# Re-timed interleaving in the fused attention and MoE kernel: the lag of the transposed shares, the step clock, and the start and rate of the token-layer stream

A Trainium2 kernel in Tile, reviewed for correctness before it was run.

## The reference

~~~python
import numpy as np
import jax
import jax.numpy as jnp
def _softmax(x, axis=-1):
    return jax.nn.softmax(x, axis=axis)
def _gelu(x):
    return jax.nn.gelu(x, approximate=True)
def _silu(x):
    return jax.nn.silu(x)
def _sigmoid(x):
    return jax.nn.sigmoid(x)
def _layernorm(x, axis=-1, eps=1e-5):
    m = jnp.mean(x, axis=axis, keepdims=True)
    v = jnp.var(x, axis=axis, keepdims=True)
    return (x - m) / jnp.sqrt(v + eps)
def _scatter_add(tgt, idx, src, axis=0):
    return tgt.at[idx].add(src)
def _segment_sum(src, seg, n):
    return jax.ops.segment_sum(src, seg, n)
kernel_name = 'mk_conv_attn_hybrid_d2_conv_nhwc128_90e233'
def setup_inputs(seed: int = 0):
    np.random.seed(seed)
    _w = jnp.asarray
    def _rec_inputs():
        import jax
        import jax.numpy as jnp
        _gk = jax.random.key(seed)
        x = -0.0005207 + 1.001 * jax.random.normal(jax.random.fold_in(_gk, 1), (4, 32, 128, 128), jnp.float32)
        return x
    x = _rec_inputs()
    def _L0_conv_setup():
        import jax, jax.numpy as jnp
        import numpy as np
        R = 2
        key = jax.random.key(seed)
        k1, k2 = jax.random.split(key)
        x = jax.random.normal(k1, (4, 32, 128, 128), dtype=jnp.float32)
        gamma = jax.random.normal(k2, (1,), dtype=jnp.float32)
        return {'x': x, 'gamma': gamma}
    _L0_conv_all = _L0_conv_setup()
    _L0_conv_in = {k: v for k, v in _L0_conv_all.items() if k in ('gamma', )}
    del _L0_conv_all
    def _L1_attn_setup():
        import jax, jax.numpy as jnp
        import numpy as np
        B, N, D = (8, 8192, 128)
        H, KQ = (8, 64)
        key = jax.random.key(seed)
        k1, k2, k3, k4 = jax.random.split(key, 4)
        std = 0.02
        x = jax.random.normal(k1, (B, N, D), dtype=jnp.float32)
        Wk = jax.random.normal(k2, (H, KQ, D), dtype=jnp.float32) * std
        Wq = jax.random.normal(k3, (H, KQ, D), dtype=jnp.float32) * std
        Wv = jax.random.normal(k4, (H, D, D), dtype=jnp.float32) * std
        return {'x': x, 'Wk': Wk, 'Wq': Wq, 'Wv': Wv}
    _L1_attn_all = _L1_attn_setup()
    _L1_attn_in = {k: v for k, v in _L1_attn_all.items() if k in ('Wk', 'Wq', 'Wv', )}
    del _L1_attn_all
    def _L1_ffn_setup():
        import jax, jax.numpy as jnp
        import numpy as np
        B, N, D, C, E, K = (8, 8192, 128, 128, 8, 2)
        key = jax.random.key(seed)
        k0, k1, k2 = jax.random.split(key, 3)
        x = jax.random.normal(k0, (B, N, D), dtype=jnp.float32)
        router_w = jax.random.normal(k1, (D, E), dtype=jnp.float32) * 0.05
        router_b = jnp.zeros((E,), dtype=jnp.float32)
        expert_w = jax.random.normal(k2, (E, D, C), dtype=jnp.float32) * (1.0 / np.sqrt(D))
        expert_b = jnp.zeros((E, C), dtype=jnp.float32)
        return {'x': x, 'router_w': router_w, 'router_b': router_b, 'expert_w': expert_w, 'expert_b': expert_b}
    _L1_ffn_all = _L1_ffn_setup()
    _L1_ffn_in = {k: v for k, v in _L1_ffn_all.items() if k in ('router_w', 'router_b', 'expert_w', 'expert_b', )}
    del _L1_ffn_all
    return {
        "x": x,
        "L0_conv_gamma": _L0_conv_in["gamma"],
        "L1_attn_Wk": _L1_attn_in["Wk"],
        "L1_attn_Wq": _L1_attn_in["Wq"],
        "L1_attn_Wv": _L1_attn_in["Wv"],
        "L1_ffn_router_w": _L1_ffn_in["router_w"],
        "L1_ffn_router_b": _L1_ffn_in["router_b"],
        "L1_ffn_expert_w": _L1_ffn_in["expert_w"],
        "L1_ffn_expert_b": _L1_ffn_in["expert_b"],
    }
def reference(x, L0_conv_gamma, L1_attn_Wk, L1_attn_Wq, L1_attn_Wv, L1_ffn_router_w, L1_ffn_router_b, L1_ffn_expert_w, L1_ffn_expert_b):
    import jax
    import jax.numpy as jnp
    def _L0_conv_ref(x, gamma):
        import jax, jax.numpy as jnp
        import numpy as np
        R = 2
        B, C, H, W = x.shape
        h, w = (H // R, W // R)
        xs = x.reshape(B, C, h, R, w, R).transpose(0, 1, 3, 5, 2, 4).reshape(B, C * R * R, h, w)
        hw = h * w
        q = xs.reshape(B, C * R * R, hw)
        energy = jnp.einsum('bci,bcj->bij', q, q)
        d = jnp.sqrt(jnp.diagonal(energy, axis1=1, axis2=2))
        energy = energy / (d[:, :, None] * d[:, None, :])
        attn = jax.nn.softmax(energy, axis=-1)
        out = jnp.einsum('bcj,bij->bci', q, attn).reshape(B, C * R * R, h, w)
        out = gamma * out + xs
        out = out.reshape(B, C, R, R, h, w).transpose(0, 1, 4, 2, 5, 3).reshape(B, C, H, W)
        return out
    def _L1_attn_ref(x, Wk, Wq, Wv):
        import jax, jax.numpy as jnp
        import numpy as np
        B, N, D = (8, 8192, 128)
        H, KQ = (8, 64)
        K = jnp.einsum('bnd,hkd->bhnk', x, Wk)
        Q = jnp.einsum('bnd,hkd->bhnk', x, Wq)
        V = jnp.einsum('bnd,hed->bhne', x, Wv)
        KtV = jnp.einsum('bhnk,bhne->bhke', K, V)
        out = jnp.einsum('bhnk,bhke->bne', Q, KtV)
        return out
    def _L1_ffn_ref(x, router_w, router_b, expert_w, expert_b):
        import jax, jax.numpy as jnp
        import numpy as np
        B, N, D, C, E, K = (8, 8192, 128, 128, 8, 2)
        router_probs = jax.nn.softmax(x @ router_w + router_b, axis=-1)
        top_p, top_i = jax.lax.top_k(router_probs, K)
        top_p = top_p / jnp.sum(top_p, axis=-1, keepdims=True)
        expert_out = jnp.einsum('bnd,edc->bnec', x, expert_w) + expert_b
        gathered = jnp.take_along_axis(expert_out, top_i[..., None], axis=2)
        return jnp.einsum('bnk,bnkc->bnc', top_p, gathered)
    def _gn(v, G=32, eps=1e-5):
        B_, H_, W_, C_ = v.shape
        g = v.reshape(B_, H_, W_, G, C_ // G)
        m = jnp.mean(g, axis=(1, 2, 4), keepdims=True)
        s = jnp.var(g, axis=(1, 2, 4), keepdims=True)
        return ((g - m) / jnp.sqrt(s + eps)).reshape(v.shape)
    def _ln_c(v, eps=1e-6):
        m = jnp.mean(v, axis=-1, keepdims=True)
        s = jnp.var(v, axis=-1, keepdims=True)
        return (v - m) / jnp.sqrt(s + eps)
    def _ln_t(v, eps=1e-5):
        m = jnp.mean(v, axis=-1, keepdims=True)
        s = jnp.var(v, axis=-1, keepdims=True)
        return (v - m) / jnp.sqrt(s + eps)
    def _to_tokens(v):
        B_, H_, W_, C_ = v.shape
        return v.reshape(B_, H_ * W_, C_)
    def _from_tokens(t, like):
        return t.reshape(like.shape)
    x = _L0_conv_ref(x, L0_conv_gamma)
    t = _to_tokens(x)
    t = t + _L1_attn_ref(_ln_t(t), L1_attn_Wk, L1_attn_Wq, L1_attn_Wv)
    t = t + _L1_ffn_ref(_ln_t(t), L1_ffn_router_w, L1_ffn_router_b, L1_ffn_expert_w, L1_ffn_expert_b)
    x = _from_tokens(t, x)
    return x
~~~

## The kernel before

This version passed the check below.

~~~python
from contextlib import ExitStack
from functools import partial
import concourse.bass as bass
import concourse.tile as tile
from concourse import mybir
from concourse.bass import ts
from concourse.masks import make_identity
from concourse._compat import with_exitstack
F32 = mybir.dt.float32
BF16 = mybir.dt.bfloat16
AF = mybir.ActivationFunctionType
ALU = mybir.AluOpType
AX = mybir.AxisListType
PSUM = bass.MemoryType.PSUM
@with_exitstack
def kernel_body(
    ctx: ExitStack,
    tc: tile.TileContext,
    x: bass.AP,
    gamma: bass.AP,
    wk: bass.AP,
    wq: bass.AP,
    wv: bass.AP,
    router_w: bass.AP,
    router_b: bass.AP,
    expert_w: bass.AP,
    expert_b: bass.AP,
    out: bass.AP,
):
    nc = tc.nc
    P = 128
    B, C, H, W = x.shape
    N = (H // 2) * (W // 2)
    NB = N // P
    CH = 512
    NCH = N // CH
    NJ = CH // P
    HW2 = W // 2
    KT = 32
    S = 32
    NH, KQ, D = wk.shape
    E = router_w.shape[1]
    const = ctx.enter_context(tc.tile_pool(name="const", bufs=1))
    xin = ctx.enter_context(tc.tile_pool(name="xin", bufs=2))
    qpool = ctx.enter_context(tc.tile_pool(name="qpool", bufs=5))
    npool = ctx.enter_context(tc.tile_pool(name="npool", bufs=11))
    big1 = ctx.enter_context(tc.tile_pool(name="big1", bufs=1))
    opool = ctx.enter_context(tc.tile_pool(name="opool", bufs=NCH + 2))
    ppool = ctx.enter_context(tc.tile_pool(name="ppool", bufs=6))
    fpool = ctx.enter_context(tc.tile_pool(name="fpool", bufs=2))
    gpool = ctx.enter_context(tc.tile_pool(name="gpool", bufs=3))
    work = ctx.enter_context(tc.tile_pool(name="work", bufs=2))
    stat = ctx.enter_context(tc.tile_pool(name="stat", bufs=2))
    ps_e = ctx.enter_context(tc.tile_pool(name="ps_e", bufs=2, space=PSUM))
    ps_o = ctx.enter_context(tc.tile_pool(name="ps_o", bufs=1, space=PSUM))
    ps_g = ctx.enter_context(tc.tile_pool(name="ps_g", bufs=1, space=PSUM))
    ps_t = ctx.enter_context(tc.tile_pool(name="ps_t", bufs=2, space=PSUM))
    ps_y = ctx.enter_context(tc.tile_pool(name="ps_y", bufs=2, space=PSUM))
    def psum_t(name):
        return ps_t.tile([P, CH], F32, tag="pt", name=name)
    ident = const.tile([P, P], F32, tag="ident", name="ident")
    make_identity(nc, ident)
    neg_half = const.tile([P, 1], F32, tag="neg_half", name="neg_half")
    nc.gpsimd.memset(neg_half, -0.5)
    rank = const.tile([P, 1, E], F32, tag="rank", name="rank")
    for e in range(E):
        nc.gpsimd.memset(rank[:, :, e : e + 1], float(E - e))
    gam = const.tile([P, 1], F32, tag="gam", name="gam")
    rw_sb = const.tile([P, E], F32, tag="rw", name="rw_sb")
    rb_sb = const.tile([P, 1, E], F32, tag="rb", name="rb_sb")
    ew_sb = const.tile([P, E, D], F32, tag="ew", name="ew_sb")
    ebd = const.tile([P, 4, D], F32, tag="eb", name="ebd")
    nc.vector.memset(ebd, 0.0)
    at_sb = const.tile([P, NH, D], F32, tag="at", name="at_sb")
    wvx = const.tile([P, NH, D + E], F32, tag="wvx", name="wvx")
    matx = const.tile([P, D + 2 * E], F32, tag="matx", name="matx")
    srw = const.tile([P, 1, E], F32, tag="srw", name="srw")
    def pow_neg_half(dst, src):
        nc.gpsimd.tensor_tensor(dst, src, neg_half.to_broadcast(list(src.shape)), ALU.pow)
    def load_weights():
        nc.scalar.dma_start(gam, gamma.partition_broadcast(P))
        nc.scalar.dma_start(rb_sb[:, 0, :], router_b.partition_broadcast(P))
        nc.scalar.dma_start(rw_sb, router_w)
        for j in range(4):
            nc.scalar.dma_start(ebd[E * j : E * j + E, j, :], expert_b)
        nc.scalar.dma_start(ew_sb, expert_w.rearrange("e d c -> d e c"))
    def setup_weights():
        raw = big1.tile([P, 3, NH, D], F32, tag="xn", name="raw_w")
        wk_sb, wq_sb, wv_sb = raw[:KQ, 0], raw[:KQ, 1], raw[:, 2]
        nc.scalar.dma_start(wk_sb, wk.rearrange("h k d -> k h d"))
        nc.scalar.dma_start(wq_sb, wq.rearrange("h k d -> k h d"))
        nc.scalar.dma_start(wv_sb, wv.rearrange("h e d -> e h d"))
        yield
        for g in range(NH // 4):
            pa = psum_t(f"pa_{g}")
            pv = psum_t(f"pv_{g}")
            for j in range(4):
                h = 4 * g + j
                nc.tensor.matmul(pa[:, ts(j, D)], wk_sb[:, h, :], wq_sb[:, h, :], start=True, stop=True)
                nc.tensor.transpose(pv[:, ts(j, D)], wv_sb[:, h, :], ident)
            nc.vector.tensor_copy(at_sb[:, 4 * g : 4 * g + 4, :], pa.rearrange("p (h d) -> p h d", d=D))
            nc.vector.tensor_copy(wvx[:, 4 * g : 4 * g + 4, :D], pv.rearrange("p (h d) -> p h d", d=D))
            yield
        pw = psum_t("pw")
        for h in range(NH):
            nc.tensor.matmul(pw[:, ts(h, E)], wv_sb[:, h, :], rw_sb, start=True, stop=True)
        ones = work.tile([P, P], F32, tag="gT", name="ones")
        nc.vector.memset(ones, 1.0)
        nc.tensor.matmul(pw[:, ts(NH, E)], ones, rw_sb, start=True, stop=True)
        nc.vector.tensor_copy(wvx[:, :, D:], pw[:, : NH * E].rearrange("p (h e) -> p h e", e=E))
        nc.vector.tensor_copy(srw[:, 0, :], pw[:, ts(NH, E)])
        nc.vector.tensor_copy(matx[:, D + E :], rw_sb)
        yield
    def tokens(ap, b):
        return ap[b].rearrange("c (s k r) w -> s r c k w", s=2, r=2)
    def load_tokens(dst, b, k0, nk):
        src = tokens(x, b)
        for s in range(2):
            for r1 in range(2):
                p0 = s * 64 + r1 * 32
                nc.sync.dma_start(dst[p0 : p0 + 32], src[s, r1, :, k0 : k0 + nk, :])
    def prep(b, kc, st):
        xx = xin.tile([P, 8, HW2, 2], F32, tag="xx", name=f"xx_{b}_{kc}")
        load_tokens(xx.rearrange("p k w r -> p k (w r)"), b, 8 * kc, 8)
        qT = qpool.tile([P, 2, NJ, P], F32, tag="qT", name=f"qT_{b}_{kc}")
        st.setdefault("qT", {})[2 * kc] = qT[:, 0]
        st["qT"][2 * kc + 1] = qT[:, 1]
        yield
        for g in range(2):
            pt = psum_t(f"ptq_{b}_{kc}_{g}")
            for jj in range(2):
                for r2 in range(2):
                    k = 4 * g + 2 * jj
                    nc.tensor.transpose(
                        pt[:, ts(2 * jj + r2, P)], xx[:, k : k + 2, :, r2].rearrange("p k w -> p (k w)"), ident
                    )
            nc.vector.tensor_copy(
                qT[:, :, 2 * g : 2 * g + 2, :].rearrange("p s j (r c) -> p (j r) s c", c=64),
                pt.rearrange("p (m s c) -> p m s c", s=2, c=64),
            )
            yield
        ss = stat.tile([P, 2 * NJ], F32, tag="ss", name=f"ss_{b}_{kc}")
        for s in range(2):
            sq = work.tile([P, NJ, P], F32, tag="sq", name=f"sq_{b}_{kc}_{s}", bufs=1)
            nc.vector.tensor_tensor(sq, qT[:, s], qT[:, s], ALU.mult)
            nc.vector.tensor_reduce(ss[:, ts(s, NJ)], sq, AX.X, ALU.add)
            yield
        rn = stat.tile([P, 2 * NJ, 1], F32, tag="rn", name=f"rn_{b}_{kc}")
        pow_neg_half(rn[:, :, 0], ss)
        yield
        for s in range(2):
            qs = work.tile([P, NJ, P], F32, tag="qs", name=f"qs_{b}_{kc}_{s}", bufs=2)
            nc.vector.tensor_tensor(qs, qT[:, s], rn[:, ts(s, NJ)].to_broadcast([P, NJ, P]), ALU.mult)
            pt = psum_t(f"ptn_{b}_{kc}_{s}")
            for j in range(NJ):
                nc.tensor.transpose(pt[:, ts(j, P)], qs[:, j, :], ident)
            qn = npool.tile([P, CH], F32, tag="qn", name=f"qn_{b}_{2 * kc + s}")
            nc.scalar.activation(qn, pt, AF.Copy)
            st.setdefault("qn", {})[2 * kc + s] = qn
            yield
    late = []
    clock = [0]
    LAG = 4
    def transposed_share(b, st, i, jc, G):
        pg = ps_g.tile([P, CH], F32, tag="pg", name=f"pg_{b}_{i}_{jc}")
        for ib in range(NJ):
            nc.tensor.matmul(
                pg.rearrange("p (a f) -> p a f", a=4), st["qT"][i][:, ib, :], G[:, :, ib],
                start=(ib == 0), stop=(ib == NJ - 1),
            )
            junk = work.tile([P, 4, P], BF16, tag="junk", name=f"junk_{b}_{i}_{jc}_{ib}")
            nc.scalar.activation(
                junk, G[:, :, ib], AF.Copy, accum_out=st["sums"][:, NJ * i + ib, jc : jc + 1]
            )
            if ib == NJ - 1:
                o = st["o"][jc].rearrange("p (j a c) -> p a j c", a=4, c=S)
                nc.vector.tensor_tensor(o, o, pg.rearrange("p (a j c) -> p a j c", a=4, c=S), ALU.add)
            yield "done" if ib == NJ - 1 else None
    def attend(b, st):
        qT, qn = st.setdefault("qT", {}), st.setdefault("qn", {})
        st["sums"] = sums = stat.tile([P, NB, NCH + 1], F32, tag="sums", name=f"sums_{b}")
        nc.gpsimd.memset(sums[:, :, NCH:], 0.0)
        st["o"] = []
        for i in range(NCH):
            po = ps_o.tile([P, CH], F32, tag="po", name=f"po_{b}_{i}")
            ending = b == B - 1 and i == NCH - 1
            order = list(range(i)) + [i] if ending else [i] + list(range(i))
            pend, given = [], []
            count = [0]
            total = NJ * (i + 1) + NJ - 1
            def values(w, blk, lo, hi, i=i, po=po, count=count, total=total):
                count[0] += 1
                nc.tensor.matmul(
                    po[:, lo:hi], qT[blk // NJ][:, blk % NJ, :], w, start=(count[0] == 1), stop=(count[0] == total)
                )
            def flush(pend=pend):
                while pend:
                    pend.pop(0)()
            for jc in order:
                if jc < i:
                    F = fpool.tile([P, 4, NJ, NJ, S], F32, tag="F", name=f"F_{b}_{i}_{jc}")
                    Fb = F.rearrange("p q ib j c -> p ib q j c")
                else:
                    pts = [psum_t(f"ptd_{b}_{i}_0"), psum_t(f"ptd_{b}_{i}_1")]
                    below = {1: pts[0][:, 3 * P :], 2: pts[1][:, : 2 * P], 3: pts[0][:, : 3 * P]}
                for j in range(NJ):
                    t = NJ * jc + j
                    c0 = 0 if jc < i else P * j
                    pe = ps_e.tile([P, CH], F32, tag="pe", name=f"pe_{b}_{i}_{t}")
                    nc.tensor.matmul(pe[:, c0:], qn[jc][:, ts(j, P)], qn[i][:, c0:], start=True, stop=True)
                    pr = ppool.tile([P, CH], F32, tag="pr", name=f"pr_{b}_{i}_{t}")
                    nc.scalar.activation(pr[:, c0:], pe[:, c0:], AF.Exp, accum_out=sums[:, t, i : i + 1])
                    flush()
                    if j == 1:
                        pend.extend(given)
                        given.clear()
                    pend.append(partial(values, pr[:, c0:], t, c0, CH))
                    if jc < i:
                        nc.vector.transpose(Fb[:, :, :, j, :], pr)
                    for ib in range(j + 1, NJ) if jc == i else ():
                        pend.append(partial(nc.tensor.transpose, below[ib][:, ts(j, P)], pr[:, ts(ib, P)], ident))
                    clock[0] += 1
                    if late and late[0][0] <= clock[0]:
                        if next(late[0][1], "done") == "done":
                            late.pop(0)
                    yield
                if jc < i:
                    G = gpool.tile([P, 4, NJ, P], F32, tag="G", name=f"G_{b}_{i}_{jc}")
                    for a in range(4):
                        for q in range(4):
                            nc.sync.dma_start(
                                G[ts(q, S), a].rearrange("p ib f -> p (ib f)"),
                                F[ts(a, S), q].rearrange("p ib j c -> p (ib j c)"),
                            )
                    late.append((clock[0] + LAG, transposed_share(b, st, i, jc, G)))
                else:
                    gd = [ppool.tile([P, CH], F32, tag="pr", name=f"gd_{b}_{i}_{n}") for n in range(2)]
                    held = {1: gd[1][:, 3 * P :], 2: gd[0][:, : 2 * P], 3: gd[1][:, : 3 * P]}
                    for ib in (2, 3, 1):
                        w = held[ib]
                        nc.scalar.activation(
                            w, below[ib], AF.Copy, accum_out=sums[:, NJ * i + ib, NCH:]
                        )
                        given.append(partial(values, w, NJ * i + ib, 0, P * ib))
            pend.extend(given)
            flush()
            o = opool.tile([P, CH], F32, tag="o", name=f"o_{b}_{i}")
            nc.vector.tensor_copy(o, po)
            st["o"].append(o)
    def finish_late():
        while late:
            for _ in late.pop(0)[1]:
                pass
    def layer1(b, st, alone):
        T = big1.tile([P, KT, D], F32, tag="T", name=f"T_{b}")
        xn = big1.tile([P, KT, D], F32, tag="xn", name=f"xn_{b}")
        turn = [0]
        def psum_s(name):
            turn[0] += 1
            if alone and turn[0] % 4 == 1:
                return ps_o.tile([P, CH], F32, tag="po", name=name)
            if alone and turn[0] % 4 == 3:
                return ps_g.tile([P, CH], F32, tag="pg", name=name)
            return psum_t(name)
        def psum_y(name):
            turn[0] += 1
            if alone and turn[0] % 2:
                return ps_e.tile([P, CH], F32, tag="pe", name=name)
            return ps_y.tile([P, CH], F32, tag="py", name=name)
        load_tokens(T, b, 0, KT)
        yield
        den = stat.tile([P, NB], F32, tag="den", name=f"den_{b}")
        nc.vector.tensor_reduce(den, st["sums"], AX.X, ALU.add)
        rd = stat.tile([P, NB], F32, tag="rd", name=f"rd_{b}")
        nc.vector.reciprocal(rd, den)
        nc.vector.tensor_scalar(rd, rd, gam, None, ALU.mult)
        yield
        rsa, nba, sda = (stat.tile([P, KT, 1], F32, tag=nm, name=f"{nm}_{b}", bufs=1) for nm in ("rsa", "nba", "sda"))
        rsf, nbf = (stat.tile([P, KT, 1], F32, tag=nm, name=f"{nm}_{b}", bufs=1) for nm in ("rsf", "nbf"))
        def row_stats(nm, u, rs_all, nb_all):
            rs, nb = rs_all[:, ts(u, 8)], nb_all[:, ts(u, 8)]
            bs = stat.tile([P, 8, 6], F32, tag="bs", name=f"bs_{nm}_{u}")
            for j in range(8):
                nc.vector.bn_stats(bs[:, j, :], T[:, 8 * u + j, :])
                if j == 3:
                    yield
            sv = stat.tile([P, 8, 2], F32, tag="sv", name=f"sv_{nm}_{u}")
            nc.vector.tensor_tensor(sv, bs[:, :, 1:3], bs[:, :, 4:6], ALU.add)
            dm = stat.tile([P, 8, 1], F32, tag="dm", name=f"dm_{nm}_{u}")
            nc.vector.tensor_tensor(dm, bs[:, :, 1:2], bs[:, :, 4:5], ALU.subtract)
            nc.vector.scalar_tensor_tensor(dm, dm, 32.0, dm, ALU.mult, ALU.mult)
            nc.vector.tensor_tensor(dm, dm, sv[:, :, 1:2], ALU.add)
            nc.vector.tensor_scalar(dm, dm, 1.0 / D, 1e-5, ALU.mult, ALU.add)
            pow_neg_half(rs[:, :, 0], dm[:, :, 0])
            nc.vector.scalar_tensor_tensor(nb, sv[:, :, 0:1], -0.5, rs, ALU.mult, ALU.mult)
        def normalise(dst, k, rs, nb):
            nc.scalar.activation(dst, T[:, k, :], AF.Identity, scale=rs[:, k, :], bias=nb[:, k, :])
        keep = {}
        pgram = ps_y.tile([P, CH], F32, tag="py", name=f"pgram_{b}")
        def divide(kc):
            df = work.tile([P, 8, HW2, 2], F32, tag="wide", name=f"df_{b}_{kc}")
            for s in range(2):
                ch = 2 * kc + s
                pb = psum_s(f"pbd_{b}_{ch}")
                for j in range(NJ):
                    blk = NJ * ch + j
                    nc.tensor.transpose(pb[:, ts(j, P)], rd[:, blk : blk + 1].to_broadcast([P, P]), ident)
                o = st["o"][ch]
                for r2 in range(2):
                    rows = slice(r2 * 64, r2 * 64 + 64)
                    nc.vector.tensor_tensor(
                        df[s * 64 : s * 64 + 64, :, :, r2],
                        o[rows].rearrange("p (k w) -> p k w", w=HW2),
                        pb[rows].rearrange("p (k w) -> p k w", w=HW2),
                        ALU.mult,
                    )
                if s == 1:
                    tk = T[:, ts(kc, 8), :]
                    nc.gpsimd.tensor_tensor(tk, tk, df.rearrange("p k w r -> p k (w r)"), ALU.add)
                yield
        def transpose_rows(g):
            pt = psum_s(f"ptx_{b}_{g}")
            for j in range(4):
                nc.tensor.transpose(pt[:, ts(j, P)], xn[:, 4 * g + j, :], ident)
            if alone:
                if g % 4 == 0:
                    keep["G"] = gpool.tile([P, 4, 4, P], F32, tag="G", name=f"xnT_{b}_{g}")
                xnT = keep["G"][:, g % 4].rearrange("p j t -> p (j t)")
            else:
                xnT = work.tile([P, CH], F32, tag="grp", name=f"xnT_{b}_{g}", bufs=3)
            nc.scalar.activation(xnT, pt, AF.Copy)
            keep[g] = xnT
        def gram_rows(u):
            for k in range(8 * u, 8 * u + 8):
                nc.tensor.matmul(pgram[:, :D], xn[:, k, :], xn[:, k, :], start=(k == 0), stop=(k == KT - 1))
        for kc in range(6):
            if kc < 4:
                yield from divide(kc)
            if 1 <= kc < 5:
                yield from row_stats(f"a{b}", kc - 1, rsa, nba)
                yield
                for k in range(8 * kc - 8, 8 * kc):
                    normalise(xn[:, k, :], k, rsa, nba)
                yield
            if 2 <= kc:
                gram_rows(kc - 2)
                yield
                if alone:
                    transpose_rows(2 * kc - 4)
                    transpose_rows(2 * kc - 3)
        gram = work.tile([P, D], F32, tag="gram", name=f"gram_{b}", bufs=1)
        nc.vector.tensor_copy(gram, pgram[:, :D])
        yield
        gv = work.tile([P, NH, D + E], F32, tag="wide", name=f"gv_{b}")
        for h0 in range(0, NH, 3):
            nh = min(3, NH - h0)
            py = ps_y.tile([P, CH], F32, tag="py", name=f"pgv_{b}_{h0}")
            res = py[:, : nh * (D + E)]
            nc.tensor.matmul(res, gram, wvx[:, h0 : h0 + nh].rearrange("p h e -> p (h e)"), start=True, stop=True)
            dst = gv[:, h0 : h0 + nh].rearrange("p h e -> p (h e)")
            if h0 == 3:
                nc.scalar.activation(dst, res, AF.Copy)
            else:
                nc.vector.tensor_copy(dst, res)
            yield
        nc.vector.reciprocal(sda, rsa)
        pm = psum_s(f"pm_{b}")
        for h in range(NH):
            nc.tensor.matmul(pm[:, : D + E], at_sb[:, h, :], gv[:, h, :], start=(h == 0), stop=(h == NH - 1))
        nc.vector.tensor_copy(matx[:, : D + E], pm[:, : D + E])
        yield
        lg = stat.tile([P, KT, E], F32, tag="lg", name=f"lg_{b}", bufs=1)
        gate = stat.tile([P, KT + 12, E], F32, tag="gate", name=f"gate_{b}", bufs=1)
        nc.gpsimd.memset(gate[:, KT:, :], 0.0)
        normed = {}
        def attention_rows(u):
            la = stat.tile([P, 8, 2 * E], F32, tag="la", name=f"la_{b}_{u}")
            for j0 in range(0, 8, 3):
                nj = min(3, 8 - j0)
                pa = psum_s(f"pat_{b}_{u}_{j0}")
                for j in range(j0, j0 + nj):
                    k = 8 * u + j
                    nc.tensor.matmul(
                        pa[:, ts(j - j0, D + 2 * E)], keep[k // 4][:, ts(k % 4, P)], matx, start=True, stop=True
                    )
                pr = pa[:, : nj * (D + 2 * E)].rearrange("p (j d) -> p j d", d=D + 2 * E)
                tg = T[:, 8 * u + j0 : 8 * u + j0 + nj, :]
                nc.vector.tensor_tensor(tg, tg, pr[:, :, :D], ALU.add)
                nc.vector.tensor_copy(la[:, j0 : j0 + nj, :], pr[:, :, D:])
                yield
            return la
        def norm_rows(g):
            xg = work.tile([P, 4, D], F32, tag="grp", name=f"xg_{b}_{g}", bufs=3)
            for j in range(4):
                normalise(xg[:, j, :], 4 * g + j, rsf, nbf)
            normed[g] = xg
        def expert_rows(g):
            pt = psum_s(f"ptf_{b}_{g}")
            for j in range(4):
                nc.tensor.transpose(pt[:, ts(j, P)], normed[g][:, j, :], ident)
            nc.scalar.activation(xn[:, ts(g, 4), :], pt.rearrange("p (j t) -> p j t", t=P), AF.Copy)
        def router_rows(u, la):
            sh = [P, 8, E]
            rows = ts(u, 8)
            w1, w2 = (stat.tile(sh, F32, tag=nm, name=f"{nm}_{b}_{u}", bufs=1) for nm in ("lw1", "lw2"))
            nc.vector.tensor_tensor(w1, nba[:, rows].to_broadcast(sh), srw.to_broadcast(sh), ALU.mult)
            nc.vector.tensor_tensor(w1, la[:, :, E:], w1, ALU.subtract)
            nc.vector.tensor_tensor(w1, w1, sda[:, rows].to_broadcast(sh), ALU.mult)
            nc.vector.tensor_tensor(w1, w1, la[:, :, :E], ALU.add)
            nc.vector.tensor_tensor(w2, nbf[:, rows].to_broadcast(sh), srw.to_broadcast(sh), ALU.mult)
            nc.vector.tensor_tensor(w2, w2, rb_sb.to_broadcast(sh), ALU.add)
            nc.vector.tensor_tensor(w1, w1, rsf[:, rows].to_broadcast(sh), ALU.mult)
            nc.vector.tensor_tensor(lg[:, rows], w1, w2, ALU.add)
        def route(h):
            sh = [P, KT // 2, E]
            rows = slice(h * KT // 2, (h + 1) * KT // 2)
            mx, ms, dn = (stat.tile([P, KT // 2, 1], F32, tag=nm, name=f"{nm}_{b}_{h}") for nm in ("mx", "ms", "dn"))
            pr, o1, o2 = (stat.tile(sh, F32, tag=nm, name=f"{nm}_{b}_{h}", bufs=1) for nm in ("prob", "oh1", "oh2"))
            v = lg[:, rows]
            nc.vector.tensor_reduce(mx, v, AX.X, ALU.max)
            nc.vector.tensor_tensor(pr, v, mx.to_broadcast(sh), ALU.subtract)
            nc.scalar.activation(pr, pr, AF.Exp)
            yield
            nc.vector.scalar_tensor_tensor(o1, pr, 1.0, rank.to_broadcast(sh), ALU.is_equal, ALU.mult)
            nc.vector.tensor_reduce(ms, o1, AX.X, ALU.max)
            nc.vector.tensor_tensor(o1, o1, ms.to_broadcast(sh), ALU.is_equal)
            nc.vector.scalar_tensor_tensor(pr, o1, -2.0, pr, ALU.mult, ALU.add)
            yield
            nc.vector.tensor_reduce(mx, pr, AX.X, ALU.max)
            nc.vector.tensor_tensor(o2, pr, mx.to_broadcast(sh), ALU.is_equal)
            nc.vector.tensor_tensor(o2, o2, rank.to_broadcast(sh), ALU.mult)
            nc.vector.tensor_reduce(ms, o2, AX.X, ALU.max)
            yield
            nc.vector.tensor_tensor(o2, o2, ms.to_broadcast(sh), ALU.is_equal)
            nc.vector.tensor_scalar(dn, mx, 1.0, None, ALU.add)
            nc.vector.reciprocal(dn, dn)
            nc.vector.tensor_tensor(o2, o2, mx.to_broadcast(sh), ALU.mult)
            nc.vector.tensor_tensor(o1, o1, o2, ALU.add)
            nc.vector.tensor_tensor(gate[:, rows], o1, dn.to_broadcast(sh), ALU.mult)
            yield
        for u in range(6):
            for g in (2 * u, 2 * u + 1):
                if u < 4 and not alone:
                    transpose_rows(g)
                    yield
            if 0 <= u - 1 < 4:
                la = yield from attention_rows(u - 1)
                yield from row_stats(f"f{b}", u - 1, rsf, nbf)
                yield
                router_rows(u - 1, la)
                yield
            for g in (2 * u - 4, 2 * u - 3):
                if 0 <= u - 2 < 4:
                    norm_rows(g)
                    expert_rows(g)
                    yield
            if u in (2, 4):
                yield from route(u // 2 - 1)
        dst = tokens(out, b)
        for g in range(KT // 4):
            pt = psum_s(f"ptg_{b}_{g}")
            nc.tensor.transpose(pt[:, :P], gate[:, 4 * g : 4 * g + 16, :].rearrange("p j e -> p (j e)"), ident)
            gT = work.tile([P, P], F32, tag="gT", name=f"gT_{b}_{g}", bufs=2)
            nc.vector.tensor_copy(gT, pt[:, :P])
            pb = psum_s(f"pbe_{b}_{g}")
            nc.tensor.matmul(pb, gT, ebd.rearrange("p j c -> p (j c)"), start=True, stop=True)
            acc = work.tile([P, 4, D], F32, tag="acc", name=f"acc_{b}_{g}", bufs=2)
            nc.vector.tensor_tensor(acc, T[:, ts(g, 4), :], pb.rearrange("p (j c) -> p j c", c=D), ALU.add)
            yield
            for jj in range(2):
                tmp = work.tile([P, 2, 4, D], F32, tag="wide", name=f"tmp_{b}_{g}_{jj}")
                for jk in range(2):
                    j = 2 * jj + jk
                    k = 4 * g + j
                    py = psum_y(f"py_{b}_{k}_0")
                    nc.tensor.matmul(py, xn[:, k, :], ew_sb[:, 0:4, :], start=True, stop=True)
                    for e in range(4):
                        nc.vector.scalar_tensor_tensor(
                            acc[:, j, :], py[:, ts(e, D)], gate[:, k, e : e + 1], acc[:, j, :], ALU.mult, ALU.add
                        )
                    yield
                    py = psum_y(f"py_{b}_{k}_1")
                    nc.tensor.matmul(py, xn[:, k, :], ew_sb[:, 4:8, :], start=True, stop=True)
                    for e in range(4):
                        nc.scalar.activation(
                            tmp[:, jk, e, :], py[:, ts(e, D)], AF.Copy, scale=gate[:, k, 4 + e : 5 + e]
                        )
                    yield
                nc.gpsimd.tensor_tensor(tmp[:, :, 0:2], tmp[:, :, 0:2], tmp[:, :, 2:4], ALU.add)
                nc.gpsimd.tensor_tensor(tmp[:, :, 0], tmp[:, :, 0], tmp[:, :, 1], ALU.add)
                rows = acc[:, 2 * jj : 2 * jj + 2, :]
                nc.gpsimd.tensor_tensor(rows, rows, tmp[:, :, 0], ALU.add)
            for s in range(2):
                for r1 in range(2):
                    p0 = s * 64 + r1 * 32
                    nc.sync.dma_start(dst[s, r1, :, ts(g, 4), :], acc[p0 : p0 + 32])
    states = [{} for _ in range(B)]
    STEPS = NJ * NCH * (NCH + 1) // 2
    LAST = STEPS - NJ * NCH
    SIDE = 152
    first = prep(0, 0, states[0])
    next(first)
    load_weights()
    for _ in first:
        pass
    for b in range(B):
        streams = []
        if b == 0:
            for kc, begin, end in ((1, 0, 8), (2, 10, 26), (3, 30, 60)):
                streams.append((prep(0, kc, states[0]), begin, end, 9))
            streams.append((setup_weights(), 60, 70, 3))
        else:
            p = states[b - 1]
            work_left = layer1(b - 1, p, False)
            streams.append((work_left, 9, 138, SIDE))
        if b + 1 < B:
            for kc, at in enumerate((96, 121, 128, 134)):
                streams.append((prep(b + 1, kc, states[b + 1]), at, at + 9, 9))
        done = [0] * len(streams)
        for t, _ in enumerate(attend(b, states[b])):
            for n, (steps, begin, end, count) in enumerate(streams):
                while t >= begin and done[n] * (end - begin) < (t + 1 - begin) * count:
                    next(steps, None)
                    done[n] += 1
        for steps, *_ in streams:
            for _ in steps:
                pass
    finish_late()
    last = states[B - 1]
    for _ in layer1(B - 1, last, True):
        pass
_INS = [
    "x",
    "L0_conv_gamma",
    "L1_attn_Wk",
    "L1_attn_Wq",
    "L1_attn_Wv",
    "L1_ffn_router_w",
    "L1_ffn_router_b",
    "L1_ffn_expert_w",
    "L1_ffn_expert_b",
]
_OUTS = [((4, 32, 128, 128), "float32")]
def kernel(**inputs):
    import numpy as _np
    import concourse.bacc as _bacc
    import concourse.tile as _tile
    from concourse import mybir as _mybir
    from concourse.bass_utils import run_bass_kernel_spmd as _run
    nc = _bacc.Bacc("TRN2", target_bir_lowering=False, num_devices=1)
    arrays, args = {}, []
    for name in _INS:
        a = _np.ascontiguousarray(inputs[name])
        arrays[f"in_{name}_dram"] = a
        args.append(nc.dram_tensor(f"in_{name}_dram", a.shape, _mybir.dt.from_np(a.dtype), kind="ExternalInput").ap())
    for i, (shape, dtype) in enumerate(_OUTS):
        dt = _mybir.dt.from_np(_np.dtype(dtype))
        args.append(nc.dram_tensor(f"out_{i}_dram", shape, dt, kind="ExternalOutput").ap())
    with _tile.TileContext(nc) as tc:
        kernel_body(tc, *args)
    r = _run(nc, [arrays], core_ids=[0])
    got = tuple(r.results[0][f"out_{i}_dram"] for i in range(len(_OUTS)))
    return got[0]
~~~

## The change

The change measures the delay between the DMA block shuffle and its consumer in units of PE work rather than in steps. The clock now advances by the width of each energy matmul, plus `NJ` for each late sub-step. Because the shares finish later, the token layer of the previous batch starts at step 14 instead of 9 and advances faster (166 calls over 126 steps). An assertion on `st["due"]` guards that every share is in before the denominators are reduced.

~~~diff
--- before.py
+++ after.py
@@ -159,9 +159,9 @@
             st.setdefault("qn", {})[2 * kc + s] = qn
             yield
     late = []
     clock = [0]
-    LAG = 4
+    LAG = 56
     def transposed_share(b, st, i, jc, G):
         pg = ps_g.tile([P, CH], F32, tag="pg", name=f"pg_{b}_{i}_{jc}")
         for ib in range(NJ):
             nc.tensor.matmul(
@@ -174,8 +174,9 @@
             )
             if ib == NJ - 1:
                 o = st["o"][jc].rearrange("p (j a c) -> p a j c", a=4, c=S)
                 nc.vector.tensor_tensor(o, o, pg.rearrange("p (a j c) -> p a j c", a=4, c=S), ALU.add)
+                st["due"] -= 1
             yield "done" if ib == NJ - 1 else None
     def attend(b, st):
         qT, qn = st.setdefault("qT", {}), st.setdefault("qn", {})
         st["sums"] = sums = stat.tile([P, NB, NCH + 1], F32, tag="sums", name=f"sums_{b}")
@@ -218,10 +219,11 @@
                     if jc < i:
                         nc.vector.transpose(Fb[:, :, :, j, :], pr)
                     for ib in range(j + 1, NJ) if jc == i else ():
                         pend.append(partial(nc.tensor.transpose, below[ib][:, ts(j, P)], pr[:, ts(ib, P)], ident))
-                    clock[0] += 1
+                    clock[0] += 2 * (CH - c0) // P
                     if late and late[0][0] <= clock[0]:
+                        clock[0] += NJ
                         if next(late[0][1], "done") == "done":
                             late.pop(0)
                     yield
                 if jc < i:
@@ -232,8 +234,9 @@
                                 G[ts(q, S), a].rearrange("p ib f -> p (ib f)"),
                                 F[ts(a, S), q].rearrange("p ib j c -> p (ib j c)"),
                             )
                     late.append((clock[0] + LAG, transposed_share(b, st, i, jc, G)))
+                    st["due"] = st.get("due", 0) + 1
                 else:
                     gd = [ppool.tile([P, CH], F32, tag="pr", name=f"gd_{b}_{i}_{n}") for n in range(2)]
                     held = {1: gd[1][:, 3 * P :], 2: gd[0][:, : 2 * P], 3: gd[1][:, : 3 * P]}
                     for ib in (2, 3, 1):
@@ -268,8 +271,9 @@
                 return ps_e.tile([P, CH], F32, tag="pe", name=name)
             return ps_y.tile([P, CH], F32, tag="py", name=name)
         load_tokens(T, b, 0, KT)
         yield
+        assert st["due"] == 0
         den = stat.tile([P, NB], F32, tag="den", name=f"den_{b}")
         nc.vector.tensor_reduce(den, st["sums"], AX.X, ALU.add)
         rd = stat.tile([P, NB], F32, tag="rd", name=f"rd_{b}")
         nc.vector.reciprocal(rd, den)
@@ -496,9 +500,10 @@
                     nc.sync.dma_start(dst[s, r1, :, ts(g, 4), :], acc[p0 : p0 + 32])
     states = [{} for _ in range(B)]
     STEPS = NJ * NCH * (NCH + 1) // 2
     LAST = STEPS - NJ * NCH
-    SIDE = 152
+    SIDE = 166
+    BEGIN = 14
     first = prep(0, 0, states[0])
     next(first)
     load_weights()
     for _ in first:
@@ -511,9 +516,9 @@
             streams.append((setup_weights(), 60, 70, 3))
         else:
             p = states[b - 1]
             work_left = layer1(b - 1, p, False)
-            streams.append((work_left, 9, 138, SIDE))
+            streams.append((work_left, BEGIN, 140, SIDE))
         if b + 1 < B:
             for kc, at in enumerate((96, 121, 128, 134)):
                 streams.append((prep(b + 1, kc, states[b + 1]), at, at + 9, 9))
         done = [0] * len(streams)
~~~

## The check

The check is the build for the chip, then a run in the instruction-level simulator with its race detector on. The run must end, and the outputs must be finite and agree with the reference within bounds. The ways it can end:

A. it passes
B. a data race: two accesses to the same memory (SBUF, PSUM or DRAM) that nothing orders, a PSUM bank conflict among them
C. a semaphore race: a wait that different increments can meet, or an increment or clear that is not ordered with a wait and can change what the wait sees
D. deadlock or hang: instructions wait on each other for ever, whether the build finds the cycle, the simulator stops, or the run times out
E. NaN or inf turns up in an output or on the way
F. wrong values: finite, but they differ from the reference by more than the check allows
G. a read of memory that was never written or still holds another tile's data, or an access out of bounds
H. the build refuses the kernel: no space, an operand or instruction that the hardware rules do not allow, or a check of the builder such as low-precision accumulation
I. the chip stops the program with an error

## The review, before the run

**Late queue against the assertion.** Off-diagonal steps add 8, diagonal steps add 8, 6, 4, 2, and each late sub-step adds 4. Traced from clock 0, `attend(0)` ends at 1468. Still queued are (7,4) with one sub-step left, (7,5) due at 1476 and (7,6) due at 1524. In `attend(1)` these finish at t=0, t=4 and t=9. `assert st["due"] == 0` runs in the second call, at t=14. The queue is empty when (1,0) is appended after t=11, so later batches repeat the pattern. The last batch calls `finish_late()` first. Safe.

**`G` slots (`gpool`, 3).** At every append, the share three places earlier has already finished in code order. For example, (4,0) is done before (4,3) and (7,1) before (7,4). With the `ending` order the count also stays at three. Safe.

**`o`, `qT`, `sums`, `pg`.** `opool` has 10 slots. `o_{b+1,2}` is written on entry to t=24 and needs `divide(0)`, which is at t=15. `qT` of kc=3 is last read at t=9 and its slot is reused around t=97. `pg` is used by one share at a time. The FIFO keeps the order of additions to each `o`, so the numerics are unchanged.

**PSUM tag `pt` (`ps_t`, 2 slots).** This is the place to distrust. Attend's diagonal block takes both slots, `ptd_.._0` and `ptd_.._1`. Their first writes are in the `flush()` of step j=1, and they are held until the three `held` copies after j=3. The token layer uses the same tag through `psum_s`.

One chain in the token layer needs `pt` again before it can give `pt` back. The tag `grp` has `bufs=3`. `xnT_0`, `xnT_1` and `xnT_2` fill it, so the ACT copy of `ptx_3` into `xnT_3` waits for `xnT_0`. `xnT_0` is read by rows k=0..3, and row 3 belongs to the second attention tile (`j0 = 3`). So `ptx_3` keeps its `pt` slot until that tile's matmuls have run. The two `ptd` tiles must not fall between them.

Calls of `layer1`, counted by yields: 31 up to `pm`, 32–35 for `transpose_rows(0..3)`, 36 for `j0=0`, 37 for `j0=3`. The total is 151 yields, which matches the old `SIDE = 152`.

- Old rate, (n−1)·129/152 from step 9: call 35 at t=37, 36 at t=38, 37 at t=39. The diagonal of i=4 starts at t=40, so the chain clears it.
- New rate, (n−1)·126/166 from step 14: calls 34 and 35 at t=39, 36 at t=40, 37 at t=41. Attend's part of t=41 (j=1 of i=4) runs before the streams of t=41.

The first-write order in `pt` is now `ptx_3`, `pat_0_0`, `ptd_4_0`, `ptd_4_1`, `pat_0_3`. With two slots, `ptx_3` holds one and `ptd_4_0` takes the one `pat_0_0` frees. `ptd_4_1` then needs a slot:

- `ptx_3` releases only after `xnT_3` has a slot, which needs `pat_0_3`, which is behind `ptd_4_1`.
- `ptd_4_0` releases only after the copies for ib=3 and ib=1 into `gd[1]`. `for ib in (2, 3, 1)` makes `gd[0]` the earlier tile of tag `pr`, and its copy reads `ptd_4_1`.

Both exits lead back to `ptd_4_1`. Reordering other ready work does not help, because first writes within a tag keep code order. This happens in `attend(1)`, the first trip with a `layer1` stream.

The other two windows are clear: `ptx_5` to `pat_1_3` spans t=45–47 and `ptx_7` to `pat_2_3` spans t=56–58. The nearest diagonals start at 40 and 60.

**Other checks.** Shapes, dtypes and operands are untouched. `next(steps, None)` tolerates 166 calls for 152. SBUF and PSUM sizes are unchanged.

Chances: A 11%, B 1%, C 1%, D 82%, E 0.5%, F 1%, G 1%, H 2%, I 0.5%.

Forecast: D

## The result

The version deadlocked.

~~~text
DeadlockException: Deadlock detected!
Tile gate_1_6310 (needed by I-6311, InstMemset from kernel.py::378) is waiting for a slot of tag 'gate' of pool 'stat' (bufs=1); all of that tag's slots are held by gate_0_3087.
Tile sums_3_8836 (needed by I-8837, InstMemset from kernel.py::183) is waiting for a slot of tag 'sums' of pool 'stat' (bufs=2); all of that tag's slots are held by sums_1_2390, sums_2_5613.
Tile lw1_0_1_3380 (needed by I-3382, InstTensorTensor from kernel.py::410) is waiting for a slot of tag 'lw1' of pool 'stat' (bufs=1); all of that tag's slots are held by lw1_0_0_3249.
Tile xnT_0_3_3133 (needed by I-3134, InstActivation from kernel.py::335) is waiting for a slot of tag 'grp' of pool 'work' (bufs=3); all of that tag's slots are held by xnT_0_0_3094, xnT_0_1_3110, xnT_0_2_3126.
Tile ptd_1_4_1_3157 (needed by I-3179, InstMatmult from kernel.py::199) is waiting for a slot of tag 'pt' of pool 'ps_t' (bufs=2); all of that tag's slots are held by ptd_1_4_0_3156, ptx_0_3_3128.
Tile pe_1_4_2_3283 (needed by I-3284, InstMatmult from kernel.py::211) is waiting for a slot of tag 'pe' of pool 'ps_e' (bufs=2); all of that tag's slots are held by pe_1_4_0_3239, pe_1_4_1_3259.
Tile xx_2_2_5307 (needed by I-5308, InstDMACopy from kernel.py::121) is waiting for a slot of tag 'xx' of pool 'xin' (bufs=2); all of that tag's slots are held by xx_2_0_4473, xx_2_1_5110.
Tile T_1_5789 (needed by I-5791, InstDMACopy from kernel.py::121) is waiting for a slot of tag 'T' of pool 'big1' (bufs=1); all of that tag's slots are held by T_0_2566.
If the tiles on a line above must be live at the same time, raise bufs= for their tag or give some of them another tag.
  line 564, in kernel: with _tile.TileContext(nc) as tc:
~~~

## The repair

A later version passed the same check. Against the failing version:

~~~diff
--- before.py
+++ after.py
@@ -194,6 +194,19 @@
                 nc.tensor.matmul(
                     po[:, lo:hi], qT[blk // NJ][:, blk % NJ, :], w, start=(count[0] == 1), stop=(count[0] == total)
                 )
+            def below(tiles, blks, i=i, given=given):
+                pt = psum_t(f"ptd_{b}_{i}_{blks[0]}")
+                gd = ppool.tile([P, CH], F32, tag="pr", name=f"gd_{b}_{i}_{blks[0]}")
+                at = 0
+                for ib in blks:
+                    for j in range(ib):
+                        nc.tensor.transpose(pt[:, at + P * j : at + P * j + P], tiles[j][:, ts(ib, P)], ident)
+                    w = gd[:, at : at + P * ib]
+                    nc.scalar.activation(
+                        w, pt[:, at : at + P * ib], AF.Copy, accum_out=sums[:, NJ * i + ib, NCH:]
+                    )
+                    given.append(partial(values, w, NJ * i + ib, 0, P * ib))
+                    at += P * ib
             def flush(pend=pend):
                 while pend:
                     pend.pop(0)()
@@ -201,9 +214,7 @@
                 if jc < i:
                     F = fpool.tile([P, 4, NJ, NJ, S], F32, tag="F", name=f"F_{b}_{i}_{jc}")
                     Fb = F.rearrange("p q ib j c -> p ib q j c")
-                else:
-                    pts = [psum_t(f"ptd_{b}_{i}_0"), psum_t(f"ptd_{b}_{i}_1")]
-                    below = {1: pts[0][:, 3 * P :], 2: pts[1][:, : 2 * P], 3: pts[0][:, : 3 * P]}
+                own = []
                 for j in range(NJ):
                     t = NJ * jc + j
                     c0 = 0 if jc < i else P * j
@@ -218,8 +229,9 @@
                     pend.append(partial(values, pr[:, c0:], t, c0, CH))
                     if jc < i:
                         nc.vector.transpose(Fb[:, :, :, j, :], pr)
-                    for ib in range(j + 1, NJ) if jc == i else ():
-                        pend.append(partial(nc.tensor.transpose, below[ib][:, ts(j, P)], pr[:, ts(ib, P)], ident))
+                    own.append(pr)
+                    if jc == i and j in (1, 2):
+                        pend.append(partial(below, own, (2, 1) if j == 1 else (3,)))
                     clock[0] += 2 * (CH - c0) // P
                     if late and late[0][0] <= clock[0]:
                         clock[0] += NJ
@@ -236,15 +248,6 @@
                             )
                     late.append((clock[0] + LAG, transposed_share(b, st, i, jc, G)))
                     st["due"] = st.get("due", 0) + 1
-                else:
-                    gd = [ppool.tile([P, CH], F32, tag="pr", name=f"gd_{b}_{i}_{n}") for n in range(2)]
-                    held = {1: gd[1][:, 3 * P :], 2: gd[0][:, : 2 * P], 3: gd[1][:, : 3 * P]}
-                    for ib in (2, 3, 1):
-                        w = held[ib]
-                        nc.scalar.activation(
-                            w, below[ib], AF.Copy, accum_out=sums[:, NJ * i + ib, NCH:]
-                        )
-                        given.append(partial(values, w, NJ * i + ib, 0, P * ib))
             pend.extend(given)
             flush()
             o = opool.tile([P, CH], F32, tag="o", name=f"o_{b}_{i}")
@@ -519,7 +522,7 @@
             work_left = layer1(b - 1, p, False)
             streams.append((work_left, BEGIN, 140, SIDE))
         if b + 1 < B:
-            for kc, at in enumerate((96, 121, 128, 134)):
+            for kc, at in enumerate((96, 124, 131, 137)):
                 streams.append((prep(b + 1, kc, states[b + 1]), at, at + 9, 9))
         done = [0] * len(streams)
         for t, _ in enumerate(attend(b, states[b])):
~~~

## Which parts matter

Each of these was run through the same check:

- only the part of the repair at lines 197 to 197 (from `def flush(pend=pend):`) of the failing version: deadlocked, as before
- only the part of the repair at lines 522 to 522 (from `for kc, at in enumerate((96, 121, 128, 134)):`) of the failing version: deadlocked, as before
- the repair without its part at lines 522 to 522 (from `for kc, at in enumerate((96, 121, 128, 134)):`) of the failing version: passed the check

## Why

**The cause.** The fault is an order of first writes in PSUM tag `pt`, which has two slots (`ps_t`, `bufs=2`). Attend's diagonal block and the token layer share that tag. The new schedule, `SIDE = 166`, `BEGIN = 14` and `streams.append((work_left, BEGIN, 140, SIDE))`, places the two `ptd` tiles inside a chain of the token layer that must not be split.

**Code order in `attend(1)`.** Call n of `layer1` falls at the first t with (n−1)·126 < (t+1−14)·166. The diagonal of i=4 starts at t = 4+8+12+16 = 40.

1. Calls 32–34 write `xnT_0_0`, `xnT_0_1` and `xnT_0_2`, which fill tag `grp` (`bufs=3`).
2. Call 35, `transpose_rows(3)`, comes at t=39. It writes `ptx_0_3`; its ACT copy goes into `xnT_0_3`.
3. Call 36, the attention tile with `j0=0`, comes at t=40.
4. In attend's part of t=41, the flush at j=1 makes the first writes of `ptd_1_4_0` and then `ptd_1_4_1`.
5. Call 37, the attention tile with `j0=3`, follows in the stream part of t=41.
6. The copies `for ib in (2, 3, 1)` come after t=43.

**The cycle.**

- `xnT_0_3` waits for a `grp` slot. The oldest holder, `xnT_0_0`, is last read by row k=3, in the tile of item 5.
- That tile is behind `ptd_1_4_1` in the order of tag `pt`.
- `ptd_1_4_1` waits for a `pt` slot, held by `ptd_1_4_0` and `ptx_0_3`.
- `ptx_0_3` is freed by the copy into `xnT_0_3`, which is blocked.
- `ptd_1_4_0` is freed by the copies into `gd[1]`. These follow `gd[0]` in tag `pr`, and the copy into `gd[0]` reads `ptd_1_4_1`.

The message's `xnT_0_3` and `ptd_1_4_1` lines name exactly these waiters and holders. `pe_1_4_2` belongs to step 46; `pe_1_4_0` and `pe_1_4_1` stay held because their `Exp` outputs are `pr` tiles behind the `gd` tiles. The lines for `lw1`, `gate`, `sums`, `xx` and `T` fit work stalled behind the cycle.

With the old numbers, 129 steps for 152 calls from step 9, calls 35, 36 and 37 fell at t=37, 38 and 39, so the chain closed one step before the diagonal.

**The repair.** The new `below(tiles, blks)` emits, block by block, the transposes into one `ptd` tile, each block followed at once by the ACT copy that empties it. It is called once for blocks (2, 1) and once for (3,). The hunks that drop `pts`, collect `own`, queue `partial(below, ...)` and delete the old `else` copies are the same rewrite.

Each `ptd` tile now needs one slot and frees it without the other tile. Even if both fell between `ptx_0_3` and the `j0=3` tile, they could pass one after the other through the slot that `ptx_0_3` does not hold. The rewrite also moves the first writes: `below` is queued at j=1 and j=2 and flushed one step later, so `ptd_1_4_2` comes at t=42 and `ptd_1_4_3` at t=43, behind the `j0=3` tile of t=41. The cycle is gone and no check is relaxed; the runs do not separate the two effects.

**What the runs decide.** Adding only the part at line 197 deadlocked, as it must: nothing queues the new function. The change of the `prep` starts to `(96, 124, 131, 137)` alone deadlocked, and the repair without it passed, so it has no part in the cure. The middle hunks were not run one by one.

**Not the cause.** `LAG` and the new `clock` units move the shares, which use `pg` and `G`, and `st["due"]` only feeds the assertion; none of them changes the order in `pt`. The error arose on leaving the `TileContext`, after batch 3 was traced, so the assertion held in the calls traced.

**Not settled.** No run put the old 152 calls, start 9 and end 138 back into the failing version, so the guilt of the new numbers rests on the arithmetic. Whether a fourth `grp` buffer would do, and would fit, was not run. A third `pt` slot would not fit as the pools stand: their one-bank tiles already take 2+1+1+2+2 = 8 banks, and PSUM has 8.

## On a chip

The build raised the error, so no program reached a chip. The objection is real, since the slots and the code order admit no schedule. Emitted as waits, the cycle would be what the Trainium skill ("Debugging Trainium Hangs") lists as a cause of hangs, an unsatisfiable set of dependencies; that step is inferred from the code and was not run.

## The review in hindsight

The review was right in letter and cause, and the message bears out its chain: `xnT_0_3` waits on `grp`, and `ptd_1_4_1` waits on `pt`, held by `ptd_1_4_0` and `ptx_0_3`.

Two steps decided it. The first was seeing that the token layer "needs `pt` again before it can give `pt` back", because `grp` has three buffers and `xnT_0` is still read by row 3 in the second attention tile.

The second was computing the trips for both rates: calls 35, 36 and 37 at t=37, 38 and 39 before the change, against 39, 40 and 41 after it. This showed that the passing version cleared the diagonal by one step.

It also closed the other way out, through `ptd_4_0`, by reading the order `(2, 3, 1)` together with the placement of the `held` copies in `gd[0]` and `gd[1]`. Its check of the assertion fits the result, since the trace ran on past it.

## What to carry to other kernels

When a change only moves the start or the rate of an interleaved stream, list the first writes in every tag that the streams share, in code order, with the step numbers worked out for the old and the new rate. Look for a tile whose release needs a later tile of the same tag, for instance through a second full tag, and count whether tiles of another stream can fall between the two. A sturdier design to look for is one that fills and empties each shared tile in one go, as the repair does; here that passed with the new rates left as they were, though the repair also moved the first writes one and two steps later, so the orders have to be listed again after such a change.
